# Keeping the comparison iota for the Vector engine's one-hot builders in a spare part of the transpose PSUM bank during the fused loop

A Trainium2 kernel in raw Bass, reviewed for correctness before it was run.

## The reference

~~~python
import numpy as np
import jax
import jax.numpy as jnp
def _softmax(x, axis=-1):
    return jax.nn.softmax(x, axis=axis)
def _gelu(x):
    return jax.nn.gelu(x, approximate=True)
def _silu(x):
    return jax.nn.silu(x)
def _sigmoid(x):
    return jax.nn.sigmoid(x)
def _layernorm(x, axis=-1, eps=1e-05):
    m = jnp.mean(x, axis=axis, keepdims=True)
    v = jnp.var(x, axis=axis, keepdims=True)
    return (x - m) / jnp.sqrt(v + eps)
def _scatter_add(tgt, idx, src, axis=0):
    return tgt.at[idx].add(src)
def _segment_sum(src, seg, n):
    return jax.ops.segment_sum(src, seg, n)
kernel_name = 'mk_gnn_resnorm_d1_gnn_r8_3df9fb'
def setup_inputs(seed: int=0):
    np.random.seed(seed)
    _w = jnp.asarray
    def _rec_inputs():
        import jax
        import jax.numpy as jnp
        _gk = jax.random.key(seed)
        x = -0.0006008 + 1.001 * jax.random.normal(jax.random.fold_in(_gk, 1), (6250, 128), jnp.float32)
        src = jax.random.randint(jax.random.fold_in(_gk, 2), (100000,), 0, 6250, jnp.int32)
        dst = jax.random.randint(jax.random.fold_in(_gk, 3), (100000,), 0, 6250, jnp.int32)
        _o = jnp.argsort(dst, stable=True)
        src = src[_o]
        dst = dst[_o]
        edge_attr_128 = 0.000167468 + 1.0002 * jax.random.normal(jax.random.fold_in(_gk, 11), (100000, 128), jnp.float32)
        return (x, src, dst, edge_attr_128)
    x, src, dst, edge_attr_128 = _rec_inputs()
    def _L0_gnn_setup():
        import jax, jax.numpy as jnp
        import numpy as np
        N_NODES = 2500
        N_EDGES = 40000
        D = 128
        LN_EPS = 1e-05
        key = jax.random.key(seed)
        k1, k2, k3, k4 = jax.random.split(key, 4)
        x = jax.random.normal(k1, (N_NODES, D), dtype=jnp.float32)
        edge_index = jax.random.randint(k2, (2, N_EDGES), 0, N_NODES, dtype=jnp.int64)
        edge_attr = jax.random.normal(k3, (N_EDGES, D), dtype=jnp.float32)
        W = jax.random.normal(k4, (3 * D, D), dtype=jnp.float32) / np.sqrt(3 * D)
        b = jnp.zeros((D,), dtype=jnp.float32)
        gamma = jnp.ones((D,), dtype=jnp.float32)
        beta = jnp.zeros((D,), dtype=jnp.float32)
        return {'x': x, 'edge_index': edge_index, 'edge_attr': edge_attr, 'W': W, 'b': b, 'gamma': gamma, 'beta': beta}
    _L0_gnn_all = _L0_gnn_setup()
    _L0_gnn_in = {k: v for k, v in _L0_gnn_all.items() if k in ('W', 'b', 'gamma', 'beta')}
    del _L0_gnn_all
    return {'x': x, 'src': src, 'dst': dst, 'edge_attr_128': edge_attr_128, 'L0_gnn_W': _L0_gnn_in['W'], 'L0_gnn_b': _L0_gnn_in['b'], 'L0_gnn_gamma': _L0_gnn_in['gamma'], 'L0_gnn_beta': _L0_gnn_in['beta']}
def reference(x, src, dst, edge_attr_128, L0_gnn_W, L0_gnn_b, L0_gnn_gamma, L0_gnn_beta):
    import jax
    import jax.numpy as jnp
    def _L0_gnn_ref(x, edge_index, edge_attr, W, b, gamma, beta):
        import jax, jax.numpy as jnp
        import numpy as np
        N_NODES = 2500
        N_EDGES = 40000
        D = 128
        LN_EPS = 1e-05
        row, col = (edge_index[0], edge_index[1])
        msg_in = jnp.concatenate([x[row], x[col], edge_attr], axis=-1)
        h = msg_in @ W + b
        mu = jnp.mean(h, axis=-1, keepdims=True)
        var = jnp.mean(jnp.square(h - mu), axis=-1, keepdims=True)
        h = (h - mu) * jax.lax.rsqrt(var + LN_EPS) * gamma + beta
        msg = jax.nn.relu(h)
        out = jax.ops.segment_sum(msg, row, num_segments=x.shape[0])
        return out
    edge_index = jnp.stack([src, dst])
    x = _layernorm(x + _L0_gnn_ref(x, edge_index, edge_attr_128, L0_gnn_W, L0_gnn_b, L0_gnn_gamma, L0_gnn_beta), axis=-1)
    return x
_drawn_inputs = setup_inputs
def setup_inputs(seed=0):
    import zlib
    import numpy as np
    out = dict(_drawn_inputs(seed))
    spreads = {'L0_gnn_b': (0.0, 0.1), 'L0_gnn_gamma': (1.0, 0.2), 'L0_gnn_beta': (0.0, 0.1)}
    factors = {}
    for name, (base, spread) in spreads.items():
        noise = np.random.default_rng([zlib.crc32(name.encode()), seed]).standard_normal(out[name].shape)
        drawn = base * np.exp(spread * noise) if base else spread * noise
        out[name] = jnp.asarray(drawn.astype(out[name].dtype))
    for name, factor in factors.items():
        out[name] = (out[name] * factor).astype(out[name].dtype)
    return out
~~~

## The kernel before

This version passed the check below.

Parts that the change does not touch are left out, as marked.

~~~python
import concourse.bass as bass
from concourse import mybir
from contextlib import ExitStack
F32 = mybir.dt.float32
BF16 = mybir.dt.bfloat16
I32 = mybir.dt.int32
ALU = mybir.AluOpType
ACT = mybir.ActivationFunctionType
AX = mybir.AxisListType
P = 128
D = 128
LN_EPS = 1e-5
COLS = 8
GE = P * COLS
HALF = GE // 2
ROW = D + 1
RING = 4
UNIT = 256
UJ = UNIT // P
SJ = 2 * UJ
AHEAD = 3
LEAD = 26
HS_RING = 8
FETCH = 4
FAR = 64
NONE = 600
WN = P // 3
WR = 3 * WN
DU = 7
DV = 8
DC = 16
def bass_gnn_resnorm(nc, x, src, dst, edge, W, b, gamma, beta, out):
    N = x.shape[0]
    E = src.shape[0]
    NB = -(-N // P)
    N_LAST = N - (NB - 1) * P
    NG = -(-E // GE)
    OVER = NG * GE - E
    C = NG * COLS
    BK = NB + 1
    NR = NG + 1
    NQ = -(-NB // 4)
    FUSED = 2 * NG - LEAD
    NLIST = 512
    W_MAX = NB * P - WN
    LEAST = -(-(E - NB * (UNIT - 1)) // UNIT)
    FIRST_FULL = (LEAD - 8) // 2
    IDLE = -(4 * FIRST_FULL - 4 - NB * (UNIT - 1) // UNIT)
    MOST = E // UNIT + IDLE
    PAIRS = 4
    LOOPED = -(-(FUSED + FETCH) // PAIRS) * PAIRS
    TRIP_ADD = NB + 1 - 2 * LOOPED + 2 * (PAIRS - 1)
    TRIP_SHIFT = 3
    MIN_TRIPS = (LEAST + TRIP_ADD) >> TRIP_SHIFT
    MAX_TRIPS = (MOST + TRIP_ADD) >> TRIP_SHIFT
# ... lines 56 to 58 left out
    STEPS = (FUSED + FETCH) // 2
    assert (FUSED + FETCH) % 2 == 0 and FIRST_FULL - 1 + STEPS <= NG and C % DC == 0 and DU * DV >= BK
    tabB = nc.dram_tensor("tabB", (NB * P, 3 * D), BF16)
    near = nc.dram_tensor("near", (NG, GE), BF16)
    rows = nc.dram_tensor("rows", (E + BK * UNIT + 2 * GE, ROW), F32)
# ... lines 64 to 71 left out
    with ctx:
        def sb(name, shape, dt=F32):
            return ctx.enter_context(nc.sbuf_tensor(name, shape, dt))
        def sem(name):
            return ctx.enter_context(nc.semaphore(name))
        def sems(name, n):
            return [sem(f"{name}{i}") for i in range(n)]
        bank = [ctx.enter_context(nc.psum_tensor(f"bank{i}", [P, 512], F32)) for i in range(8)]
# ... lines 80 to 107 left out
        U_MAX = 1.0625
        GAIN_MIN = 1e-30
# ... lines 110 to 137 left out
        SUMS, TABA, HS, PRE = NB * ROW, NB * 3 * D // 2, HS_RING // 2 * SJ * ROW, 2 * SJ * D
# ... lines 139 to 142 left out
        hs_room = room[:, SUMS + TABA:SUMS + TABA + HS]
        hs_low = [hs_room[:, k * SJ * ROW:(k + 1) * SJ * ROW].rearrange("p (j c) -> p j c", j=SJ) for k in range(HS_RING // 2)]
        pre_room = room[:, SUMS + TABA + HS:SUMS + TABA + HS + PRE]
        pre = [pre_room[:, k * SJ * D:(k + 1) * SJ * D].rearrange("p (j d) -> p j d", j=SJ) for k in range(2)]
        selT_room = room[:, SUMS + TABA + HS + PRE:SUMS + TABA + HS + PRE + 512].bitcast(BF16)
        selT = [selT_room[:, k * SJ * P:(k + 1) * SJ * P] for k in range(2)]
        assert SUMS + TABA + HS + PRE + 512 <= BK * C // 2
        a_left = pre_room[:, 0:512].rearrange("p (t d) -> p t d", t=4)
# ... lines 151 to 166 left out
        ent = small[:, at3:at3 + 8].rearrange("p (v c) -> p v c", v=2)
        assert at3 + 8 <= 2 * NLIST and 4 * NLIST <= HS
        r_row = pre_room[0:1, 512:512 + NLIST]
        too_far = below_end[0:1, 0:4 * STEPS].rearrange("o (k w) -> o k w", w=4)
# ... lines 171 to 176 left out
        B_ROOM = (DU + DV + 3) * C // 2
# ... lines 178 to 182 left out
        DM = DU * DC
# ... lines 184 to 198 left out
        hot_room = turn[:, 2 * HALF + GE:2 * HALF + GE + RING * COLS * BK // 2].bitcast(BF16)
        hot = [hot_room[:, k * COLS * BK:(k + 1) * COLS * BK].rearrange("p (j b) -> p j b", j=COLS) for k in range(RING)]
        src_i = turn[:, 0:C].bitcast(I32)
        near_out = turn[0:NG, 2 * HALF:2 * HALF + HALF].bitcast(BF16)
# ... lines 203 to 208 left out
        xT = late
        sel = [late[:, k * SJ * P:(k + 1) * SJ * P].rearrange("p (j n) -> p j n", j=SJ) for k in range(RING)]
        sel_top = [late[:, k * SJ * P:(k + 1) * SJ * P].bitcast(BF16).rearrange("p (j n h) -> p j n h", j=SJ, h=2)[:, :, :, 1] for k in range(RING)]
        MSG = RING * SJ * P
        msg_room = late[:, MSG:MSG + 2 * SJ * ROW].rearrange("p (k j c) -> p k j c", k=2, j=SJ)
        JUNK = MSG + 2 * SJ * ROW
        junk_room = late[:, JUNK:JUNK + 2 * SJ * D]
        MORE_HS = JUNK + 2 * SJ * D
        hs_high = [late[:, MORE_HS + k * SJ * ROW:MORE_HS + (k + 1) * SJ * ROW].rearrange("p (j c) -> p j c", j=SJ) for k in range(HS_RING // 2)]
        hs = hs_low + hs_high
        assert MORE_HS + HS_RING // 2 * SJ * ROW <= NB * P
        junk = [junk_room[:, k * SJ * D:(k + 1) * SJ * D].rearrange("p (j d) -> p j d", j=SJ) for k in range(2)]
        b_rows = late[:, 0:RING * COLS * 3 * D // 2].bitcast(BF16).rearrange("p (k j c) -> p k j c", k=RING, j=COLS)
        b_part = late[:, 0:RING * COLS * 3 * D // 2].bitcast(BF16).rearrange("p (k j v d) -> p k j v d", k=RING, j=COLS, v=3)
        b_whole = turn[:, 2 * HALF:2 * HALF + HALF].rearrange("p (j d) -> p j d", j=4)
        dst_i = near_bc[:].rearrange("p k e -> p (k e)").bitcast(I32)[:, 0:C]
        dst_idx = sb("dst_idx", [P, RING, COLS], I32)
        ssq = sb("ssq", [P, 2, SJ])
        std = sb("std", [P, 2, SJ])
        rstd = sb("rstd", [P, 2, SJ])
        CH = 7
        NCH = NB // CH
        ACT_CHUNKS = (2, 4)
        STD_LAG = 3
        y = sums[:, :, 0:D]
        y_small = p1[:, NB * D:NB * (D + 11)]
        ystat = y_small[:, 0:NB * 6].rearrange("p (t c) -> p t c", t=NB)
        ymv = y_small[:, NB * 6:NB * 8].rearrange("p (t c) -> p t c", t=NB)
        ystd = y_small[:, NB * 8:NB * 9]
        yrstd = y_small[:, NB * 9:NB * 10]
        yshift = y_small[:, NB * 10:NB * 11]
        B_BANK = (6, 7, 0, 1)
        E_BANK, H_BANK, T_BANK, A_BANK, O_BANK = 1, 2, 4, 5, 7
        ranks_ps = bank[0][:, 0:BK]
        turned = bank[T_BANK][:].bitcast(BF16)[:, 0:SJ * P]
        o_ps = [bank[k][:, 0:2 * ROW].rearrange("p (v c) -> p v c", v=2) for k in (O_BANK, H_BANK)]
        s_iota = sem("iotas_made")
        s_zero = sem("pool_constants_made")
        s_const = sem("dve_constants_made")
        s_idx_in = sem("src_loaded")
        s_dst_in = sem("dst_loaded")
        s_w = sem("weights_loaded")
        s_v = sem("gamma_loaded")
        s_vb = sem("other_vectors_loaded")
        s_x = sems("x_part_loaded", 6)
        s_xl = sem("x_last_loaded")
        s_dve = sem("dve_chain")
        s_wc = sem("weights_centred")
        s_bias = sem("bias_centred")
        s_idx_f = sem("indices_as_float")
        s_idx_t = sem("indices_turned")
# ... lines 260 to 286 left out
        s_lt = sem("units_by_group_turned")
        s_lr = sem("unit_of_each_place_known")
        s_lb = sem("unit_of_each_place_spread")
        s_fill0 = sem("last_pad_filled")
        s_l1 = sem("list_rows_made")
        s_l2 = sem("list_rows_picked")
        s_l3 = sem("list_entries_made")
        s_l4 = sem("list_entries_turned")
        s_list = sem("list_made")
        s_am = sem("a_multiplied")
        s_ahi = sem("a_high_made")
        s_ar = sem("a_rest_made")
        s_amid = sem("a_mid_made")
        s_alo = sem("a_low_made")
        s_ready = sem("summing_rooms_cleared")
        s_turn = sem("pool_turns")
        e_ready = sems("e_loaded", RING)
        e_turned = sem("e_turned")
        eT_ready = sem("eT_copied")
        w_ready = sems("window_loaded", RING)
        n_ready = sems("window_offsets_loaded", RING)
        b_sum = sem("b_parts_added")
        hdt_made = sem("dst_selectors_made")
        hot_made = sem("block_onehot_made")
        h_done = sem("edges_multiplied")
        rank_mm = sem("ranks_summed")
        rank_read = sem("ranks_read")
        rank_sum = sem("ranks_reduced")
        pos_ready = sem("positions_made")
        lo_ready = sem("node_numbers_staged")
        st_ready = sem("rows_staged")
# ... lines 318 to 323 left out
        n_selT = sem("selectors_turned")
        n_selTc = sem("selT_copied")
        n_a = sem("a_rows_selected")
        n_pre = sem("pre_made")
# ... lines 328 to 345 left out
        COUNTED = {4: (0, 17), 5: (17, 33), 6: (33, H2), 8: (H2, H2 + 17), 9: (H2 + 17, H2 + 33), 10: (H2 + 33, NG)}
        A_AT, LIST_AT = 11, 12
        assert A_AT + NQ <= LEAD - 1 and LIST_AT + 10 <= LEAD - FETCH
        U0 = 5
        U1 = (NG - 1) // RING - 1
        def below(n, d, lim):
            return isinstance(n, int) and n + d < lim
        def group_trips(eng, step):
            for g in range(RING * U0):
# ... lines 355 to 384 left out
        HS_TURN = FUSED + FETCH
# ... lines 386 to 397 left out
        def hs_free(s, lag, drained):
            ring = PAIRS if drained else HS_RING
            return None if below(s, lag, ring) else s + (lag - ring + 1)
        def o_at(s, c, lag):
            if isinstance(s, int):
                return (s + lag) % 2 if s + lag >= FUSED - 2 else 0
            return (c + lag) % 2
        def groups_without_window(eng):
# ... lines 406 to 410 left out
        def entry(eng, regs, table, s, top):
            eng.load(regs, table[0:1, bass.ds(s, 1), :].rearrange("o s v -> o (s v)"))
            return [eng.snap(r, min_val=0, max_val=top) for r in regs]
        def slot(c, lag):
            return (c + lag) % RING
        block = ctx.enter_context(nc.Block())
        @block.sync
        def _(sp):
# ... lines 419 to 426 left out
            def load_edges(g, k):
                last = isinstance(g, int) and g == NG - 1
                sp.dma_start(e_sb[:, k, :].rearrange("p (h e) -> p h e", h=2), edge_last if last else edge_groups[g]).then_inc(e_ready[k], 16)
            load_edges(0, 0)
            for q in range(NQ):
# ... lines 432 to 442 left out
            def fill_pad(bk):
                at = sp.value_load(pad_i[0:1, bk:bk + 1], min_val=0, max_val=E + NB * UNIT)
                sp.dma_start(rows_ap[bass.ds(at, UNIT), :].rearrange("(p j) c -> p (j c)", j=UJ),
                             fill_rows).then_inc(s_fill0 if bk == NB - 1 else s_fill, 16)
            regs = [sp.alloc_register(f"sp_off{v}") for v in range(2)]
            def landed(k, u):
                sp.wait_ge(st_free[k], (u + 1) * 16 * COLS)
            def load_pair(s, c, q, r, drained=False):
                kk, _ = hs_at(s, c, q, r, FETCH)
                at = entry(sp, regs, off_i, s + FETCH, E + NB * UNIT)
                free = hs_free(s, FETCH, drained)
                if free is not None:
                    sp.wait_ge(n_pre, free)
                for v in range(2):
                    sp.dma_start(hs[kk][:, v * UJ:(v + 1) * UJ, :],
                                 rows_ap[bass.ds(at[v], UNIT), :].rearrange("(p j) c -> p j c", j=UJ)).then_inc(hs_ready[kk], 16)
            with sp.If_eq(groups_without_window(sp), 0):
                def load_near(g, k):
# ... lines 461 to 543 left out
        def _(pool):
# ... lines 545 to 567 left out
            def scatter(g, k):
                pool.wait_ge(pos_ready, g + 1)
                pool.wait_ge(lo_ready, g + 1)
                early = isinstance(g, int) and g == 0
                pool.wait_ge(st_ready, 2 * g + (1 if early else 2))
                settle()
                for j in range(COLS):
# ... lines 575 to 601 left out
            for c in range(NCH):
                yc = y[:, c * CH:(c + 1) * CH, :]
                nc.gpsimd.tensor_tensor(yc, yc, gain[:].unsqueeze(1).to_broadcast([P, CH, D]), ALU.mult).then_inc(f_gain, 1)
        @block.tensor
        def _(pe):
# ... lines 607 to 650 left out
            def count_groups(lo, hi):
                pe.wait_ge(s_hot, 1 if hi <= NG // 2 else 2)
                pe.wait_ge(s_blo, NQ)
                for g in range(lo, hi):
# ... lines 655 to 658 left out
            def sum_counts():
                pe.wait_ge(s_cnt_r, 1)
                pe.matmul(bank[T_BANK][0:NR, 0:BK], upto[0:NR, 0:NR], cnt[:], start=True, stop=True).then_inc(s_cum, 1)
            x_turn(0)
            pe.wait_ge(s_idx_f, 1)
# ... lines 664 to 719 left out
            def turn_units():
                pe.wait_ge(s_l0, 1)
                pe.matmul(bank[T_BANK][0:1, 0:NR], t_now, ident[0:NR, 0:NR], start=True, stop=True).then_inc(s_lt, 1)
            def spread_places():
                pe.wait_ge(s_lr, 1)
# ... lines 725 to 754 left out
            def turn_selectors(s, c):
                pe.wait_ge(n_sel, s + 2)
                if not below(s, 1, 1):
                    pe.wait_ge(n_selTc, s + 1)
                for j in range(SJ):
                    mm = pe.transpose(turned[:, j * P:(j + 1) * P], sel_top[slot(c, 1)][:, j, :], ident_bf[:])
                mm.then_inc(n_selT, 1)
            def select_tile(s, c, at, jj):
                b2 = (c + 1) % 2
                if jj == 0:
                    pe.wait_ge(n_selTc, s + 2)
                    if not below(s, 1, 2):
                        pe.wait_ge(n_pre, s)
# ... lines 768 to 897 left out
        def _(act):
# ... lines 899 to 950 left out
            def copy_selT(s, c):
                b2 = (c + 1) % 2
                act.wait_ge(n_selT, s + 2)
                if not below(s, 1, 2):
                    act.wait_ge(n_a, s)
                nc.scalar.copy(selT[b2], turned).then_inc(n_selTc, 1)
            def squares(s, c):
                b2 = c % 2
# ... lines 959 to 1034 left out
        def _(dve):
# ... lines 1036 to 1040 left out
            dve.wait_ge(s_iota, 11)
            nc.vector.tensor_scalar(ident[:], iota_row[:], iota_col[:], None, ALU.is_equal).then_inc(s_const, 1)
            nc.vector.tensor_scalar(ident_bf[:], iota_row[:], iota_col[:], None, ALU.is_equal)
            nc.vector.tensor_scalar(minus_bf[:], iota_row[:], iota_col[:], -1.0, ALU.is_equal, ALU.mult)
            nc.vector.tensor_scalar(before[:], iota_row[:], iota_col[:], None, ALU.is_gt)
            nc.vector.tensor_scalar(not_before[:], iota_row[:], iota_col[:], None, ALU.is_le)
            nc.vector.tensor_scalar(upto, iota_row[:], iota_col[:], None, ALU.is_ge)
            nc.vector.tensor_scalar(is_end[:], iota_col[:], float(NG), None, ALU.is_equal)
            link(nc.vector.tensor_scalar(third_i[:], iota_col[:], 171.0, None, ALU.mult))
# ... lines 1050 to 1070 left out
            link(nc.vector.tensor_scalar(w_mean[:], w_mean[:], 1.0 / D, None, ALU.mult))
            link(nc.vector.tensor_tensor(wc[:], w_sb, w_mean[:].unsqueeze(2).to_broadcast([P, 3, D]), ALU.subtract))
            dve.wait_ge(s_v, 16)
            link(nc.vector.tensor_scalar(sgn[:], gb, 0.0, 2.0, ALU.is_ge, ALU.mult))
            link(nc.vector.tensor_scalar(sgn[:], sgn[:], -1.0, None, ALU.add))
            nc.vector.tensor_tensor(wc[:], wc[:], sgn[:].unsqueeze(1).to_broadcast([P, 3, D]), ALU.mult).then_inc(s_wc, 1)
            x_copy(0)
            dve.wait_ge(s_idx_in, 48)
# ... lines 1079 to 1121 left out
            link(nc.vector.tensor_tensor(diagonal, bank[2][0:DM, 0:DV * DC].rearrange("p (v c) -> p v c", v=DV),
                                         same_col.unsqueeze(1).to_broadcast([DM, DV, DC]), ALU.mult))
            link(nc.vector.tensor_reduce(col_counts, diagonal, AX.X, ALU.add))
            nc.vector.tensor_tensor(spread, u_step.unsqueeze(2).to_broadcast([DM, DU, DV]),
                                    col_counts.unsqueeze(1).to_broadcast([DM, DU, DV]), ALU.mult).then_inc(s_spread, 1)
            x_copy(10)
            for h in range(2):
                a = nc.vector.tensor_scalar(near_out[:, h * HALF:(h + 1) * HALF].rearrange("g (j p) -> g p j", j=4),
                                            idx_f[:, 1, h * HALF:(h + 1) * HALF].rearrange("g (p j) -> g p j", j=4),
                                            w_low[:, h:h + 1], None, ALU.subtract)
                x_copy(11 + h)
            a.then_inc(s_near, 1)
            link(nc.vector.memset(dup[:], 0.0))
            repeats(0, 14)
            dve.wait_ge(s_tot, 1)
            link(nc.vector.tensor_scalar(room_of[:], bank[3][:, 0:BK], float(UNIT), None, ALU.add))
            link(nc.vector.tensor_tensor_scan(end_at[:], room_of[:], room_of[:], 0.0, ALU.add, ALU.bypass))
            nc.vector.tensor_tensor(start[:], end_at[:], room_of[:], ALU.subtract).then_inc(s_base, 1)
            nc.vector.tensor_scalar(pad_i[:], end_at[0:1, :], float(-UNIT), None, ALU.add).then_inc(s_pads, 1)
            dve.wait_ge(s_wbc, 1)
            link(nc.vector.tensor_copy(w_i[:], bank[2][0:1, 128:2 * NG + 129]))
            nc.vector.tensor_tensor(w_i[0:1, 2 * NG:2 * NG + 1], w_i[0:1, 2 * NG:2 * NG + 1], bank[2][0:1, 2 * NG + 129:2 * NG + 130], ALU.add).then_inc(s_wi, 1)
            def block_onehot(g, k):
                if not below(g, 0, RING):
                    dve.wait_ge(rank_mm, g - 2)
                nc.vector.tensor_tensor(hot[k], iota_blk[:].unsqueeze(1).to_broadcast([P, COLS, BK]),
                                        hi_bf[:, bass.ds(g * COLS, COLS)].unsqueeze(2).to_broadcast([P, COLS, BK]),
                                        ALU.is_equal).then_inc(hot_made, 1)
            block_onehot(0, 0)
            block_onehot(1, 1)
            dve.wait_ge(s_vb, 32)
            link(nc.vector.tensor_reduce(b_mean[:], vecs[:, 0, :], AX.X, ALU.add))
            link(nc.vector.tensor_scalar(b_mean[:], b_mean[:], 1.0 / D, None, ALU.mult))
            nc.vector.scalar_tensor_tensor(bc[:], vecs[:, 0, :], b_mean[:], sgn[:], ALU.subtract, ALU.mult).then_inc(s_bias, 1)
            def final_vectors():
                link(nc.vector.tensor_tensor(gain[:], gb, sgn[:], ALU.mult))
                link(nc.vector.tensor_scalar(floor[:], gain[:], GAIN_MIN, None, ALU.max))
                link(nc.vector.reciprocal(floor[:], floor[:]))
                link(nc.vector.scalar_tensor_tensor(floor[:], beta_bc, -(float(D) ** -0.5), floor[:], ALU.mult, ALU.mult))
                link(nc.vector.tensor_scalar(floor[:], floor[:], -U_MAX, U_MAX, ALU.max, ALU.min))
                link(nc.vector.tensor_scalar(gain[:], gain[:], float(D) ** 0.5, None, ALU.mult))
                nc.vector.scalar_tensor_tensor(lift[:], gain[:], -U_MAX, beta_bc, ALU.mult, ALU.max)
            def count_onehot(h, lo, hi):
                half = slice(h * C // 2, (h + 1) * C // 2)
                for bk in range(lo, hi):
# ... lines 1167 to 1173 left out
            def list_rows():
                dve.wait_ge(s_cum, 1)
                link(nc.vector.tensor_copy(cum[:], bank[T_BANK][0:NR, 0:BK]))
                nc.vector.tensor_copy(fl_i[:, 0, :], cum[:])
                link(nc.vector.tensor_tensor(fl_i[:, 1, :], cum[:], cnt[:], ALU.subtract))
# ... lines 1179 to 1188 left out
            def list_places():
                by_four = iota_list[0:1, 0:4 * STEPS].rearrange("o (k w) -> o k w", w=4)
                dve.wait_ge(s_lt, 1)
                nc.vector.memset(behind[:, 0:1], 0.0)
                link(nc.vector.scalar_tensor_tensor(missing, bank[T_BANK][0:1, FIRST_FULL - 1:FIRST_FULL - 1 + STEPS], -4.0,
                                                    by_four[:, :, 0], ALU.add, ALU.subtract))
                link(nc.vector.tensor_tensor_scan(behind[:, 1:STEPS + 1], missing, missing, 0.0, ALU.min, ALU.bypass))
                nc.vector.scalar_tensor_tensor(done_by, behind[:, 1:STEPS + 1], 4.0, by_four[:, :, 0], ALU.add, ALU.add)
                units = r_row[:, 0:4 * STEPS].rearrange("o (k w) -> o k w", w=4)
                link(nc.vector.tensor_tensor(units, by_four, behind[:, 0:STEPS].unsqueeze(2).to_broadcast([1, STEPS, 4]), ALU.add))
                link(nc.vector.tensor_tensor(too_far, units, done_by.unsqueeze(2).to_broadcast([1, STEPS, 4]), ALU.is_ge))
                nc.vector.scalar_tensor_tensor(units, too_far, float(NONE), units, ALU.mult, ALU.add)
                nc.vector.tensor_scalar(r_row[:, 4 * STEPS:NLIST], iota_list[0:1, 4 * STEPS:NLIST], behind[:, STEPS:STEPS + 1], None,
# ... lines 1202 to 1209 left out
            def list_groups():
                dve.wait_ge(s_lb, 1)
                nc.vector.tensor_copy(r_ent[:], bank[O_BANK][:, 0:4])
                link(nc.vector.tensor_scalar(below_end, bank[T_BANK][0:NR, 0:NLIST], t_now, None, ALU.is_lt))
                nc.vector.scalar_tensor_tensor(chosen, bank[T_BANK][0:NR, 0:NLIST], t_old, below_end, ALU.is_ge, ALU.mult).then_inc(s_l1, 1)
            def list_entries():
                nc.vector.tensor_scalar(pad_at[:], end_at[:], float(-UNIT), None, ALU.add)
                nc.vector.memset(reached[:, :, NB:BK], 0.0)
                dve.wait_ge(s_l2, 1)
                picked = bank[T_BANK][:, 0:8 * NB].rearrange("p (c v b) -> p c v b", c=4, v=2)
                link(nc.vector.tensor_tensor(reached[:, :, 0:NB], picked[:, :, 0, :], r_ent[:].unsqueeze(2).to_broadcast([P, 4, NB]), ALU.is_le))
                link(nc.vector.tensor_reduce(ent[:, 0, :], reached[:, :, 0:NB], AX.X, ALU.add))
                nc.vector.tensor_scalar(ent[:, 0, :], ent[:, 0, :], -1.0, None, ALU.add)
# ... lines 1223 to 1227 left out
            def list_tables():
                dve.wait_ge(s_l4, 1)
                nc.vector.tensor_copy(blk_i, bank[T_BANK][0:1, :].rearrange("o (s v) -> o s v", v=2))
                nc.vector.tensor_copy(off_i, bank[O_BANK][0:1, :].rearrange("o (s v) -> o s v", v=2)).then_inc(s_list, 1)
            def clear_sums():
# ... lines 1233 to 1248 left out
            def rank_products(g, k):
                dve.wait_ge(rank_mm, g + 1)
                if not below(g, 0, 1):
                    dve.wait_ge(rank_sum, g)
                nc.vector.tensor_tensor(prod[:], hot[k], ranks_ps.unsqueeze(1).to_broadcast([P, COLS, BK]), ALU.mult).then_inc(rank_read, 1)
            def rank_sums(g):
                dve.wait_ge(rank_read, g + 1)
# ... lines 1256 to 1264 left out
            def add_run(s, c, at, v, drained=False):
                if v == 0:
                    dve.wait_ge(n_o, s - 2)
                if not (v == 0 and below(s, -3, 1)):
                    dve.wait_ge(n_run, 2 * (s - 3) + v)
                yb = sums[:, bass.ds(at[v], 1), :].squeeze(1)
                nc.vector.tensor_tensor(yb, yb, o_ps[o_at(s, c, -3) if drained else 0][:, v, :], ALU.add).then_inc(n_run, 1)
            def add_pair(s, c, q, r):
                b2, kk = c % 2, hs_at(s, c, q, r, 0)[0]
                dve.wait_ge(n_a, s + 1)
                if not below(s, 0, 2):
                    dve.wait_ge(n_ssq, s - 1)
                    dve.wait_ge(n_msg, s - 1)
                nc.vector.tensor_tensor(pre[b2], bank[A_BANK + b2][:].rearrange("p (j d) -> p j d", j=SJ),
                                        hs[kk][:, :, 0:D], ALU.add).then_inc(n_pre, 1)
            def root_inverse(s, c):
                b2 = (c - 1) % 2
                dve.wait_ge(n_std, s)
                if not below(s, -1, 2):
                    dve.wait_ge(n_msg, s - 2)
                nc.vector.reciprocal(rstd[:, b2, :], std[:, b2, :]).then_inc(n_rs, 1)
            def messages(s, c):
                b2 = (c - 1) % 2
                dve.wait_ge(n_rs, s)
                if not below(s, -1, 2):
                    dve.wait_ge(n_o, s - 2)
                for j in range(SJ):
                    a = nc.vector.scalar_tensor_tensor(msg_room[:, b2, j, 0:D], pre[b2][:, j, :], rstd[:, b2, j:j + 1],
                                                       floor[:], ALU.mult, ALU.max)
                a.then_inc(n_msg, 1)
            def selectors(s, c, q, r):
                kk, hk = slot(c, 2), hs_at(s, c, q, r, 2)
                dve.wait_ge(hs_ready[hk[0]], hk[1] * 32)
                if not below(s, 2, RING):
                    dve.wait_ge(n_o, s + 3 - RING)
                nc.vector.tensor_tensor(sel[kk], iota_row[:].unsqueeze(1).to_broadcast([P, SJ, P]),
                                        hs[hk[0]][:, :, D].unsqueeze(2).to_broadcast([P, SJ, P]), ALU.is_equal).then_inc(n_sel, 1)
            after_setup = chain[0]
            dve.wait_ge(s_wi, 1)
            with dve.If_eq(groups_without_window(dve), 0):
                def dst_selectors(g, k, u):
                    dve.wait_ge(n_ready[k], u * 16 + 16)
                    if not below(g, 0, 2):
                        dve.wait_ge(h_done, 2 * g - 2)
                    nc.vector.tensor_scalar(hot_dT[k % 2], near_bc[:, k, :], third[:], None, ALU.is_equal).then_inc(hdt_made, 1)
                rank_products(0, 0)
                rank_sums(0)
                positions(0, 0, 0)
                dst_selectors(0, 0, 0)
                def step(g, k, u):
                    last = isinstance(g, int) and g == NG - 1
                    k1, u1 = slot(k, 1), u + (k + 1) // RING
                    for h in range(2):
                        s, c, q, r = pair_of(g, h)
                        if not below(s, -3, 0):
                            at = entry(dve, regs, blk_i, s - 3, NB - 1)
                            add_run(s, c, at, 0)
                        if not below(s, -1, 0):
                            root_inverse(s, c)
                        if not below(s, -3, 0):
                            add_run(s, c, at, 1)
                        if not below(s, -1, 0):
                            messages(s, c)
                        if h == 1 and not last:
                            rank_products(g + 1, k1)
                        if not below(s, 0, 0):
                            add_pair(s, c, q, r)
                        if h == 0:
                            if not last:
                                dst_selectors(g + 1, k1, u1)
                            if g + 2 < NG:
                                block_onehot(g + 2, slot(k, 2))
                        elif not last:
                            rank_sums(g + 1)
                        if not below(s, 2, 0):
                            selectors(s, c, q, r)
                        if h == 1 and not last:
                            positions(g + 1, k1, u1)
                        t = 2 * g + h
                        if A_AT < t <= A_AT + NQ:
                            a_low(t - A_AT - 1)
                        if A_AT <= t < A_AT + NQ:
                            a_rest(t - A_AT)
                        if t == A_AT + NQ:
                            dve.wait_ge(s_list, 1)
                            number_messages()
                    if g < 4:
                        count_onehot(g // 2, g % 2 * BK // 2, BK // 2 if g % 2 == 0 else BK)
                    if g == 4:
                        repeats(14, NG)
                    if 2 * g == LIST_AT + 10:
                        final_vectors()
                    if 2 * g == LIST_AT - 2:
                        read_counts()
                        clear_sums()
                    if 2 * g == LIST_AT:
                        list_rows()
                    if 2 * g == LIST_AT + 2:
                        list_places()
                    if 2 * g == LIST_AT + 4:
                        list_groups()
                    if 2 * g == LIST_AT + 6:
                        list_entries()
                    if 2 * g == LIST_AT + 8:
                        list_tables()
                every_group(step)
            with dve.Else():
                chain_fused, chain[0] = chain[0], after_setup
                dve.wait_ge(dst_t, 1)
                for q in range(4):
                    dve.wait_ge(s_tab[q], 16 * (NQ // 4 + (q < NQ % 4)))
                for h in range(2):
                    o = dst_i.rearrange("p (g j) -> p j g", j=COLS)[:, 4 * h:4 * h + 4, :]
                    a = nc.vector.tensor_copy(o, bank[2 + h][:, 0:4 * NG].rearrange("p (j g) -> p j g", j=4))
                a.then_inc(s_col, 1)
                dve.wait_ge(s_col, 2)
                def dst_numbers(g, k):
                    nc.vector.tensor_copy(dst_idx[:, k, :], dst_i[:, bass.ds(g * COLS, COLS)]).then_inc(dsti_ready, 1)
                dst_numbers(0, 0)
                dst_numbers(1, 1)
                repeats(14, NG)
# ... lines 1386 to 1391 left out
                list_groups()
                list_entries()
                list_tables()
                clear_sums()
                dve.wait_ge(s_list, 1)
                for q in range(NQ):
                    a_rest(q)
                    a_low(q)
                rank_products(0, 0)
                rank_sums(0)
                positions(0, 0, 0)
                def step(g, k, u):
                    last = isinstance(g, int) and g == NG - 1
                    k1, u1 = slot(k, 1), u + (k + 1) // RING
                    if not (isinstance(g, int) and g + 2 >= NG):
                        block_onehot(g + 2, slot(k, 2))
                    if not last:
                        rank_products(g + 1, k1)
                        rank_sums(g + 1)
                        positions(g + 1, k1, u1)
                    if not (isinstance(g, int) and g + 2 >= NG):
                        kk = (k + 2) % RING
                        if not below(g, 2, RING):
                            dve.wait_ge(b_ready[kk], (u + (k + 2) // RING) * 16 * COLS)
                        dst_numbers(g + 2, kk)
                    dve.wait_ge(b_ready[k], (u + 1) * 16 * COLS)
                    for h in range(2):
                        dve.wait_ge(h_done, 2 * g + h + 1)
                        parts = b_part[:, k, 4 * h:4 * h + 4, :, :]
                        if not (h == 0 and below(g, 0, 1)):
                            dve.wait_ge(st_ready, 2 * g + h)
                        nc.vector.tensor_tensor(b_whole, parts[:, :, 1, :], parts[:, :, 2, :], ALU.add).then_inc(b_sum, 1)
# ... lines 1424 to 1432 left out
                    dve.wait_ge(st_free[k], 16 * COLS * ((NG - 1 - k) // RING + 1))
                number_messages()
                def step(s, c, q, r, on):
                    if on(-3):
                        at = entry(dve, regs, blk_i, s - 3, NB - 1)
                        add_run(s, c, at, 0)
                    if on(-1):
                        root_inverse(s, c)
                    if on(-3):
                        add_run(s, c, at, 1)
                    if on(-1):
                        messages(s, c)
                    if on(0):
                        add_pair(s, c, q, r)
                    if on(2):
                        selectors(s, c, q, r)
                pair_trips(dve, step)
            def step(s, c, q, r, on):
                if on(-3):
                    at = entry(dve, regs, blk_i, s - 3, NB - 1)
                if on(0):
                    add_pair(s, c, q, r)
                if on(-3):
                    add_run(s, c, at, 0, True)
                if on(-1):
                    root_inverse(s, c)
                if on(-3):
                    add_run(s, c, at, 1, True)
                if on(-1):
                    messages(s, c)
                if on(2):
                    selectors(s, c, q, r)
            drain_trips(dve, trip_count(dve), step)
            for c in range(NCH + 1):
                if c < NCH:
                    yc, y2c = y[:, c * CH:(c + 1) * CH, :], y2[:, c * CH:(c + 1) * CH, :]
                    dve.wait_ge(f_eb, c + 1)
                    nc.vector.tensor_tensor(y2c, y2c, x_in[:, c * CH:(c + 1) * CH, :], ALU.add).then_inc(f_lift, 1)
                    dve.wait_ge(f_lift, c + 1)
                    dve.wait_ge(f_gain, c + 1)
                    nc.vector.tensor_tensor(yc, yc, y2c, ALU.add).then_inc(f_add, 1)
                    dve.wait_ge(f_add, c + 1)
                    for t in range(c * CH, (c + 1) * CH):
                        a = nc.vector.bn_stats(ystat[:, t, :], y[:, t, :])
                    a.then_inc(f_st, 1)
                    dve.wait_ge(f_st, c + 1)
                    for t in range(c * CH, (c + 1) * CH):
# ... lines 1480 to 1492 left out
_INS = ['x', 'src', 'dst', 'edge_attr_128', 'L0_gnn_W', 'L0_gnn_b', 'L0_gnn_gamma', 'L0_gnn_beta']
_OUTS = [((6250, 128), 'float32')]
def kernel(**inputs):
# ... lines 1496 to 1501 left out
    for name in _INS:
        a = _np.ascontiguousarray(inputs[name])
        arrays[f"in_{name}_dram"] = a
        args.append(nc.dram_tensor(f"in_{name}_dram", a.shape, _mybir.dt.from_np(a.dtype), kind="ExternalInput").ap())
    for i, (shape, dtype) in enumerate(_OUTS):
        dt = _mybir.dt.from_np(_np.dtype(dtype))
        args.append(nc.dram_tensor(f"out_{i}_dram", shape, dt, kind="ExternalOutput").ap())
# ... lines 1509 to 1513 left out
~~~

## The change

In the fused loop, `selectors` and `block_onehot` compare two SBUF operands, so each takes the second SBUF read interface that the Vector engine shares with GpSimd. The change copies `iota_row` once into unused columns of PSUM bank `T_BANK` and uses that copy as the first operand, so only one SBUF stream is left. A wait on `n_selTc` keeps these reads apart from the selector transposes and their evacuation in the same bank. The fallback path and the drain loop keep the SBUF iotas.

~~~diff
--- before.py
+++ after.py
@@ -240,8 +240,9 @@
         B_BANK = (6, 7, 0, 1)
         E_BANK, H_BANK, T_BANK, A_BANK, O_BANK = 1, 2, 4, 5, 7
         ranks_ps = bank[0][:, 0:BK]
         turned = bank[T_BANK][:].bitcast(BF16)[:, 0:SJ * P]
+        iota_ps = bank[T_BANK][:, 256:256 + P]
         o_ps = [bank[k][:, 0:2 * ROW].rearrange("p (v c) -> p v c", v=2) for k in (O_BANK, H_BANK)]
         s_iota = sem("iotas_made")
         s_zero = sem("pool_constants_made")
         s_const = sem("dve_constants_made")
@@ -298,8 +299,9 @@
         s_ar = sem("a_rest_made")
         s_amid = sem("a_mid_made")
         s_alo = sem("a_low_made")
         s_ready = sem("summing_rooms_cleared")
+        s_iota_ps = sem("iota_in_psum")
         s_turn = sem("pool_turns")
         e_ready = sems("e_loaded", RING)
         e_turned = sem("e_turned")
         eT_ready = sem("eT_copied")
@@ -1140,16 +1142,16 @@
             nc.vector.tensor_scalar(pad_i[:], end_at[0:1, :], float(-UNIT), None, ALU.add).then_inc(s_pads, 1)
             dve.wait_ge(s_wbc, 1)
             link(nc.vector.tensor_copy(w_i[:], bank[2][0:1, 128:2 * NG + 129]))
             nc.vector.tensor_tensor(w_i[0:1, 2 * NG:2 * NG + 1], w_i[0:1, 2 * NG:2 * NG + 1], bank[2][0:1, 2 * NG + 129:2 * NG + 130], ALU.add).then_inc(s_wi, 1)
-            def block_onehot(g, k):
+            def block_onehot(g, k, numbers):
                 if not below(g, 0, RING):
                     dve.wait_ge(rank_mm, g - 2)
-                nc.vector.tensor_tensor(hot[k], iota_blk[:].unsqueeze(1).to_broadcast([P, COLS, BK]),
+                nc.vector.tensor_tensor(hot[k], numbers.unsqueeze(1).to_broadcast([P, COLS, BK]),
                                         hi_bf[:, bass.ds(g * COLS, COLS)].unsqueeze(2).to_broadcast([P, COLS, BK]),
                                         ALU.is_equal).then_inc(hot_made, 1)
-            block_onehot(0, 0)
-            block_onehot(1, 1)
+            block_onehot(0, 0, iota_blk[:])
+            block_onehot(1, 1, iota_blk[:])
             dve.wait_ge(s_vb, 32)
             link(nc.vector.tensor_reduce(b_mean[:], vecs[:, 0, :], AX.X, ALU.add))
             link(nc.vector.tensor_scalar(b_mean[:], b_mean[:], 1.0 / D, None, ALU.mult))
             nc.vector.scalar_tensor_tensor(bc[:], vecs[:, 0, :], b_mean[:], sgn[:], ALU.subtract, ALU.mult).then_inc(s_bias, 1)
@@ -1291,14 +1293,14 @@
                 for j in range(SJ):
                     a = nc.vector.scalar_tensor_tensor(msg_room[:, b2, j, 0:D], pre[b2][:, j, :], rstd[:, b2, j:j + 1],
                                                        floor[:], ALU.mult, ALU.max)
                 a.then_inc(n_msg, 1)
-            def selectors(s, c, q, r):
+            def selectors(s, c, q, r, numbers):
                 kk, hk = slot(c, 2), hs_at(s, c, q, r, 2)
                 dve.wait_ge(hs_ready[hk[0]], hk[1] * 32)
                 if not below(s, 2, RING):
                     dve.wait_ge(n_o, s + 3 - RING)
-                nc.vector.tensor_tensor(sel[kk], iota_row[:].unsqueeze(1).to_broadcast([P, SJ, P]),
+                nc.vector.tensor_tensor(sel[kk], numbers.unsqueeze(1).to_broadcast([P, SJ, P]),
                                         hs[hk[0]][:, :, D].unsqueeze(2).to_broadcast([P, SJ, P]), ALU.is_equal).then_inc(n_sel, 1)
             after_setup = chain[0]
             dve.wait_ge(s_wi, 1)
             with dve.If_eq(groups_without_window(dve), 0):
@@ -1331,14 +1333,16 @@
                             add_pair(s, c, q, r)
                         if h == 0:
                             if not last:
                                 dst_selectors(g + 1, k1, u1)
-                            if g + 2 < NG:
-                                block_onehot(g + 2, slot(k, 2))
                         elif not last:
                             rank_sums(g + 1)
+                        if not below(s, 1, 0):
+                            dve.wait_ge(n_selTc, s + 2)
+                        if h == 0 and g + 2 < NG:
+                            block_onehot(g + 2, slot(k, 2), iota_ps[:, 0:BK] if 2 * g > LIST_AT + 8 else iota_blk[:])
                         if not below(s, 2, 0):
-                            selectors(s, c, q, r)
+                            selectors(s, c, q, r, iota_ps)
                         if h == 1 and not last:
                             positions(g + 1, k1, u1)
                         t = 2 * g + h
                         if A_AT < t <= A_AT + NQ:
@@ -1366,8 +1370,10 @@
                     if 2 * g == LIST_AT + 6:
                         list_entries()
                     if 2 * g == LIST_AT + 8:
                         list_tables()
+                        nc.vector.tensor_copy(iota_ps, iota_row[:]).then_inc(s_iota_ps, 1)
+                        dve.wait_ge(s_iota_ps, 1)
                 every_group(step)
             with dve.Else():
                 chain_fused, chain[0] = chain[0], after_setup
                 dve.wait_ge(dst_t, 1)
@@ -1403,9 +1409,9 @@
                 def step(g, k, u):
                     last = isinstance(g, int) and g == NG - 1
                     k1, u1 = slot(k, 1), u + (k + 1) // RING
                     if not (isinstance(g, int) and g + 2 >= NG):
-                        block_onehot(g + 2, slot(k, 2))
+                        block_onehot(g + 2, slot(k, 2), iota_blk[:])
                     if not last:
                         rank_products(g + 1, k1)
                         rank_sums(g + 1)
                         positions(g + 1, k1, u1)
@@ -1444,9 +1450,9 @@
                         messages(s, c)
                     if on(0):
                         add_pair(s, c, q, r)
                     if on(2):
-                        selectors(s, c, q, r)
+                        selectors(s, c, q, r, iota_row[:])
                 pair_trips(dve, step)
             def step(s, c, q, r, on):
                 if on(-3):
                     at = entry(dve, regs, blk_i, s - 3, NB - 1)
@@ -1460,9 +1466,9 @@
                     add_run(s, c, at, 1, True)
                 if on(-1):
                     messages(s, c)
                 if on(2):
-                    selectors(s, c, q, r)
+                    selectors(s, c, q, r, iota_row[:])
             drain_trips(dve, trip_count(dve), step)
             for c in range(NCH + 1):
                 if c < NCH:
                     yc, y2c = y[:, c * CH:(c + 1) * CH, :], y2[:, c * CH:(c + 1) * CH, :]
~~~

## The check

The check is the build for the chip, then a run in the instruction-level simulator with its race detector on. The run must end, and the outputs must be finite and agree with the reference within bounds. The ways it can end:

A. it passes
B. a data race: two accesses to the same memory (SBUF, PSUM or DRAM) that nothing orders, a PSUM bank conflict among them
C. a semaphore race: a wait that different increments can meet, or an increment or clear that is not ordered with a wait and can change what the wait sees
D. deadlock or hang: instructions wait on each other for ever, whether the build finds the cycle, the simulator stops, or the run times out
E. NaN or inf turns up in an output or on the way
F. wrong values: finite, but they differ from the reference by more than the check allows
G. a read of memory that was never written or still holds another tile's data, or an access out of bounds
H. the build refuses the kernel: no space, an operand or instruction that the hardware rules do not allow, or a check of the builder such as low-precision accumulation
I. the chip stops the program with an error

## The review, before the run

**Placement.** `turned` is 512 bf16 columns, which is fp32 columns 0..255 of bank 4. `iota_ps` is columns 256..383, so the bytes are disjoint. The bank and quadrants are shared, and the Trainium skill's PSUM page makes any two engines on one bank and quadrant a collision, reads included. Ordering must therefore cover the whole bank.

**PE and ACT against the DVE reads.** `FUSED = 2 * NG - LEAD` with NG = 98 gives 170, so s appears to be 2g + h - 26.
- `turn_selectors(s)` waits `n_sel, s + 2`, and `copy_selT(s)` then raises `n_selTc` to s + 2.
- DVE step s waits `n_selTc, s + 2` before both new reads. At that point the transposes and the ACT copy for pair s+1 are finished.
- The next PE write to the bank needs `n_sel` at s + 3. Only `selectors(s)` supplies that, on completion and after `block_onehot` in program order.
- Both directions are closed.

**Start of the loop.** `iota_ps` is written at the end of g = 10, where 2g = 20 = LIST_AT + 8.
- The first reader is `block_onehot(13)` at g = 11 (s = -4). The next are at g = 12 (s = -2).
- The wait is skipped there, but PE cannot transpose until `n_sel` is 1, which `selectors(-2)` produces.
- At s = -1 the wait asks for 1, which is the copy of pair 0.
- The write-then-read on DVE is closed by `dve.wait_ge(s_iota_ps, 1)`.

**Other users of bank 4.** The list stage is the other visible user in this phase. Its last PE write is covered by `dve.wait_ge(s_l4, 1)` in `list_tables`. The A products already overlap the list stage in time, so they presumably use other banks.

**Deadlock.** The new wait follows `add_run`, `root_inverse`, `messages`, `rank_products`, `add_pair`, `dst_selectors` and `rank_sums`. In this step, only `block_onehot(g+2)`, `selectors(s)` and `positions(g+1)` are newly held back, and in the next, what stands before its `add_pair`.
- The transposes for pair s+1 need `selectors(s-1)`, which is already done.
- Rank products for g+1 use a one-hot made in step g-1.
- The next step's `add_pair` already depended on the same copy through `n_a`, so the wait only moves earlier.
- PE and ACT step order is partly hidden. A cycle would need one of them to consume something held back here, such as group g+2's one-hot, before pair s+1's transpose or copy. `rank_read` makes that implausible for the one-hot.

**Counts.** `s_iota_ps` is raised once and waited on once, in one branch. At s = 169 the wait is for 171, supplied by `copy_selT(169)`. The drain and `Else` paths pass SBUF iotas.

**Operand rules.** Each comparison has one PSUM input and one SBUF input, which is legal. The iota write is presumably fp32, as is the bank. Transposes clear written-bits, not data, so the iota survives each trip. All 128 partitions are written.

**Numerics.** The comparison is exact for small integers. `iota_ps[:, 0:BK]` must equal `iota_blk`, whose definition is hidden. Block numbers 0..49 are the natural reading; a scaled iota would give wrong values.

**Least trusted place.** `list_tables` runs `tensor_copy(blk_i, bank[T_BANK][0:1, :]...)`, which reads all 512 columns of partition 0. One DVE instruction later, `tensor_copy(iota_ps, iota_row[:])` overwrites columns 256..383 there. No wait stands between them; `s_list` is raised but not waited on at this point.
- This is a write after a read on one in-order engine, with the `off_i` copy between.
- The skill's VectorE page documents stale same-engine reads after writes, and says the next op normally does not start until the pipe empties. That makes this direction physically benign.
- The kernel elsewhere does wait in such cases, for example `dve.wait_ge(n_msg, s - 1)` in `add_pair`. A detector that ignores program order within an engine would report it.
- No line closes this suspicion; only in-order execution does.

Chances: A 0.60, B 0.25, C 0.01, D 0.05, E 0.01, F 0.04, G 0.01, H 0.02, I 0.01.

Forecast: A

## The result

The version failed with a data race.

~~~text
RaceCondition: Single-core race (core 0)
WRITE(bank4) without proper synchronization with prior op READ(bank4) which is DVE instruction #333, but this WRITE is only synchronized with DVE instructions through #331.
Prior Instruction I-39215 : DVE TensorCopy wait:S[list_entries_turned]>=1 out=[dt.int32@pair_i_set:[[1024, 1], [4, 256], [1, 2]]] in=[dt.float32@bank4_set:[[512, 1], [1, 512]]] 
Current Instruction I-39217 : DVE TensorCopy out=[dt.float32@bank4_set+256:[[512, 128], [1, 128]]] in=[dt.float32@iota_row_set:[[128, 128], [1, 128]]]  update:S[iota_in_psum]++1
~~~

## The repair

A later version passed the same check. Against the failing version:

~~~diff
--- before.py
+++ after.py
@@ -1365,18 +1365,19 @@
                         list_rows()
                     if 2 * g == LIST_AT + 2:
                         list_places()
                     if 2 * g == LIST_AT + 4:
                         list_groups()
                     if 2 * g == LIST_AT + 6:
                         list_entries()
                     if 2 * g == LIST_AT + 8:
                         list_tables()
+                        dve.wait_ge(s_list, 1)
                         nc.vector.tensor_copy(iota_ps, iota_row[:]).then_inc(s_iota_ps, 1)
                         dve.wait_ge(s_iota_ps, 1)
                 every_group(step)
             with dve.Else():
                 chain_fused, chain[0] = chain[0], after_setup
                 dve.wait_ge(dst_t, 1)
                 for q in range(4):
                     dve.wait_ge(s_tab[q], 16 * (NQ // 4 + (q < NQ % 4)))
                 for h in range(2):
~~~

## Why

**The pair of instructions.** `list_tables` runs two DVE copies in a row:

`nc.vector.tensor_copy(blk_i, bank[T_BANK][0:1, :].rearrange("o (s v) -> o s v", v=2))`

`nc.vector.tensor_copy(off_i, bank[O_BANK][0:1, :].rearrange("o (s v) -> o s v", v=2)).then_inc(s_list, 1)`

The change puts a third copy directly after them, in the same `if 2 * g == LIST_AT + 8:` block:

`nc.vector.tensor_copy(iota_ps, iota_row[:]).then_inc(s_iota_ps, 1)`

`T_BANK` is 4. The first copy reads all 512 fp32 columns of partition 0 of bank 4. The third writes `bank[T_BANK][:, 256:256 + P]`, which is columns 256 to 383 on 128 partitions. They share 128 columns of partition 0. Those columns hold entries 128 to 191 of the list, two values each.

**How it becomes the tool's message.** The prior instruction waits `S[list_entries_turned]>=1`, which is the `s_l4` wait. It reads bank 4 as `[[512, 1], [1, 512]]`. The current one writes `bank4_set+256` as `[[512, 128], [1, 128]]` and updates `iota_in_psum`. Their numbers, I-39215 and I-39217, leave one place between them, which fits the `off_i` copy.

The tool counts the read as DVE instruction #333 and finds the write synchronized with DVE only through #331. Program order on DVE did not count as order for this checker. It wants a semaphore that a DVE instruction at or after the read has raised on completion and that the writer's side has waited for, or an explicit drain between the two.

Nothing of the kind stands there. `s_list` is raised by the `off_i` copy, but the visible DVE wait for it on this path is at `t == A_AT + NQ`. NB is 49, so NQ is 13 and t is 24, in group 12. The iota copy is issued at the end of group 10. The added `dve.wait_ge(s_iota_ps, 1)` comes after the write. It orders later reads of the iota behind the write, and does nothing for earlier reads of the bank.

**The repair.** One line, `dve.wait_ge(s_list, 1)`, is placed before the iota copy. `s_list` is raised when the `off_i` copy completes. That copy follows the `blk_i` read on the same in-order engine, so its completion also covers the read. The checker accepts this, since the later version passed.

This is a real order and not a silenced check: the write cannot issue until the read is over. It should not hang, because the increment comes from an earlier DVE instruction, and the passing run agrees.

**What has nothing to do with it.** The repair leaves alone the `n_selTc` wait, the new `numbers` parameters, the moved `block_onehot` call and the placement of `iota_ps`. The later version passed with all of them unchanged. So the bank sharing in the steady loop with PE and ACT was ordered well enough.

**Not settled.** The output does not say which increment gives the bound #331, nor what #332 is. The failing run stopped at its first race, so only the later pass shows that no other was waiting behind it.

## On a chip

Harm on a chip is unlikely but not shown: both accesses come from one in-order queue with the `off_i` copy between them, and the Trainium skill's VectorE page measured stale reads after writes on one engine, which one intervening DVE op removed, but not a write overtaking an earlier read. If the write did overtake, some or all of the block numbers in list entries 128 to 191 could be replaced by iota values, and sums could go to the wrong place. This rests on that page and the code; no chip run is shown.

## The review in hindsight

The review found the exact pair. It named the `blk_i` read of all 512 columns, the overwrite of columns 256 to 383, and that `s_list` "is raised but not waited on at this point". It gave B 0.25 and still forecast A.

The step that went wrong is "That makes this direction physically benign", allowed to weigh against a report from the race detector. The check asks whether something orders the accesses in the detector's terms, not whether hardware would get away with it. The review saw that a detector which ignores program order within an engine would report the pair, yet put most of its weight on one that credits that order, with no evidence from the code.

The code pointed the other way before any run. The review itself cited `dve.wait_ge(n_msg, s - 1)` in `add_pair`. That is DVE waiting on DVE's own `messages` before it rewrites `pre`, which is the same write-after-read on one engine. `root_inverse` does it again for `rstd` with `dve.wait_ge(n_msg, s - 2)`. A kernel that passed this detector and carries such waits is evidence, though not proof, that the detector asks for them. With "No line closes this suspicion" written down, B was the consistent forecast.

Its analysis of the steady loop against PE and ACT, of deadlock and of operand rules agrees with the later pass.

## What to carry to other kernels

When a new write goes into a PSUM bank or buffer that had an earlier use, find the last reader of the overlapping bytes, including readers on the same engine, and in PSUM also the other engines' last accesses to the same bank and quadrant. For each, point to a wait before the write that covers it, for example on a semaphore that is raised on completion of that access, or of a later compute instruction on its own in-order engine; for one on the writer's own engine an explicit drain serves too. This race detector does not accept program order within the Vector engine, so a write after a read needs a wait or an explicit drain just as a read after a write does. A wait placed after the new write protects only what follows it. Self-waits already in a passing kernel are a hint of what its checker demands.
